# A change to a kernel

A Trainium2 kernel in Tile for eight cores. Each change is traced through the code before it is run; then its result is given, and at the end why.

## The inputs

From the reference program:

~~~python
kernel_name = 'mk_xattn_ffn_d2_seqx_r8_1b7051'
~~~

The reference program's inputs, by name, type and shape, before any split over the cores:

~~~text
x: bfloat16 [4, 512, 128]
ctx_1024: bfloat16 [4, 32, 128]
L0_xattn_Wq: bfloat16 [128, 128]
L0_xattn_bq: bfloat16 [128]
L0_xattn_Wk: bfloat16 [128, 128]
L0_xattn_bk: bfloat16 [128]
L0_xattn_Wv: bfloat16 [128, 128]
L0_xattn_bv: bfloat16 [128]
L0_xattn_Wo: bfloat16 [128, 128]
L0_xattn_bo: bfloat16 [128]
L0_ffn_We: bfloat16 [8, 128, 128]
L0_ffn_be: bfloat16 [8, 128]
L0_ffn_Wg: bfloat16 [128, 8]
L0_ffn_bg: bfloat16 [8]
L1_xattn_conv_w: bfloat16 [4, 128, 128]
L1_xattn_conv_b: bfloat16 [128]
L1_ffn_w_router: bfloat16 [8, 128]
L1_ffn_w1: bfloat16 [8, 128, 176]
L1_ffn_w2: bfloat16 [8, 176, 128]
L1_ffn_w3: bfloat16 [8, 128, 176]
~~~

## The kernel

This version passes the check below. Lines that stand in the diff are not repeated here, as marked.

~~~python
import numpy as np
import concourse.bass as bass
from concourse import mybir
BF = mybir.dt.bfloat16
F32 = mybir.dt.float32
HF = mybir.dt.float16
ALU = mybir.AluOpType
# ... lines 8 to 314 stand in the diff
        nc.sync.dma_start(
            out=out.rearrange("b (h j p) d -> p (b h) j d", h=2, p=128),
            in_=every[:].rearrange("p r (j d) -> p r j d", j=2),
        )
~~~

## The check

Each version is built for the chip and then run in the instruction-level simulator with its race detector on. The run must end, and the outputs must be finite and agree with the reference within bounds. A version can fail by a data race, a semaphore race, a deadlock, NaN or inf, wrong values, a read of memory that it has not written, or a refusal by the build. The simulator fills memory that was never written with NaN and refuses most reads of bytes that still belong to an earlier tile. Tile gives a tile its slot at its first write; tiles of one tag take their slots in the order in which the code first writes them, while other ready work may be reordered; a deadlock over slots is found when the kernel is built.

## Change 1, to the kernel above

~~~diff
--- before.py
+++ after.py
@@ -8,307 +8,370 @@
 ACTF = mybir.ActivationFunctionType
 AX = mybir.AxisListType
 EPS = 1e-5
+STR = [1, 2, 4, 5, 6, 8, 9]
 def input_shard_spec():
     return {
         "x": (("core_a", "core_b"), "hbm", None),
         "ctx_1024": (("core_a", "core_b"), None, None),
     }
 def _tables():
-    b16 = np.float16
     p = np.arange(128)
     eye = np.eye(128, dtype=np.float32)
-    mk = (((p[:, None] // 8) == np.arange(16)[None, :])).astype(np.float32)
-    g = np.arange(4)
     h = np.arange(16)
-    mv = (h[None, None, :] == 4 * g[None, :, None] + (p[:, None, None] // 32)).astype(np.float32)
+    mk = ((p[:, None] // 8) == h[None, :]).astype(np.float32)
+    mv = (h[None, None, :] == 4 * np.arange(4)[None, :, None] + (p[:, None, None] // 32)).astype(np.float32)
     ob = np.repeat(mv, 8, axis=2).reshape(128, 512)
-    c = np.arange(512)
-    ns = np.zeros((128, 512), np.float32)
-    ns[:16] = -((c[None, :] // 32) == h[:, None]).astype(np.float32)
-    base = np.concatenate([eye, -eye, 0.5 * eye, mk, mv.reshape(128, 64), ob, np.ones((128, 128), np.float32), ns], axis=1)
+    base = np.concatenate([eye, mk, ob], axis=1)
+    ns = -((np.arange(512)[None, :] // 32) == h[:, None]).astype(np.float32)
+    lo = np.zeros((128, 14), np.float32)
+    for i, c in enumerate(STR):
+        e = (128 * c) // 176
+        lo[:, i] = (128 * c + p) < 176 * (e + 1)
+        lo[:, 7 + i] = 1 - lo[:, i]
     par = []
     for pid in range(8):
         hh = pid % 2
         s = 8 if hh == 0 else 32
-        t = np.arange(128)
-        sa = (t[:, None] == t[None, :] + s).astype(np.float32)
-        sb = (t[:, None] == t[None, :] + s - 128).astype(np.float32)
+        sa = (p[:, None] == p[None, :] + s).astype(np.float32)
+        sb = (p[:, None] == p[None, :] + s - 128).astype(np.float32)
         e2 = np.zeros((128, 128), np.float32)
+        e1 = np.zeros((128, 128), np.float32)
         if hh == 1:
-            for r in range(32):
-                e2[r, 96 + r] = 1.0
-        e1 = np.zeros((128, 8, 128), np.float32)
-        if hh == 0:
-            for r in range(8):
-                e1[r, pid + 1, 120 + r] = 1.0
-        par.append(np.concatenate([sa, sb, e2, e1.reshape(128, 1024)], axis=1))
-    return base.astype(b16), np.stack(par).astype(b16)
+            e2[np.arange(32), 96 + np.arange(32)] = 1.0
+        else:
+            e1[np.arange(8), 120 + np.arange(8)] = 1.0
+        par.append(np.concatenate([sa, sb, e2, e1, lo], axis=1))
+    return base.astype(np.float16), ns.astype(np.float16), np.stack(par).astype(np.float16)
 def kernel(tc, ins, outs):
     nc = tc.nc
     out = outs[0]
-    base_np, par_np = _tables()
+    base_np, ns_np, par_np = _tables()
     base_d = nc.inline_tensor(base_np, name="cbase")
+    ns_d = nc.inline_tensor(ns_np, name="cnsel")
     par_d = nc.inline_tensor(par_np, name="cpar")
-    NB = base_np.shape[1]
-    NP = par_np.shape[2]
     V, S, T, G = nc.vector, nc.scalar, nc.tensor, nc.gpsimd
     with (
         tc.sbuf_pool(name="cst", bufs=1) as cp,
-        tc.sbuf_pool(name="wk", bufs=2) as wk,
-        tc.psum_pool(name="psa", bufs=5) as psa,
-        tc.psum_pool(name="psb", bufs=3) as psb,
+        tc.psum_pool(name="psa", bufs=2) as psa,
+        tc.psum_pool(name="psb", bufs=2) as psb,
     ):
-        xin = cp.tile([128, 2, 128], BF, name="xin")
-        nc.sync.dma_start(out=xin[:], in_=ins["x"].rearrange("b (j p) d -> p (b j) d", p=128))
-        base = cp.tile([128, NB], HF, name="base")
-        nc.scalar.dma_start(out=base[:], in_=base_d[:, :])
-        ctx = cp.tile([32, 128], BF, name="ctx")
-        nc.sync.dma_start(out=ctx[:], in_=ins["ctx_1024"].rearrange("b k d -> (b k) d"))
-        o = 0
-        eye = base[:, 0:128]
-        neye = base[:, 128:256]
-        heye = base[:, 256:384]
-        mk = base[:, 384:400]
-        mv = base[:, 400:464].rearrange("p (g h) -> p g h", g=4)
-        ob = base[:, 464:976].rearrange("p (g c) -> p g c", g=4)
-        ones = base[0:1, 976:1104]
-        nsel = base[0:16, 1104:1616].rearrange("p (g c) -> p g c", g=4)
-        def ld(eng, name, shape, src):
-            t = cp.tile(shape, BF, name=name)
+        def bankA(j, name, shape, dt=F32):
+            return psa.tile(shape, dt, name=f"{name}{j}", tag=f"A{j}")
+        def bankB(j, name, shape, dt=F32):
+            return psb.tile(shape, dt, name=f"{name}{j}", tag=f"B{j}")
+        def sb(name, shape, dt=HF):
+            return cp.tile(shape, dt, name=name)
+        def ld(name, shape, src, dt=BF, eng=nc.sync):
+            t = cp.tile(shape, dt, name=name)
             eng.dma_start(out=t[:], in_=src)
             return t
-        wk_ = ld(nc.scalar, "Wk", [128, 128], ins["L0_xattn_Wk"][:, :])
-        wq_ = ld(nc.sync, "Wq", [128, 128], ins["L0_xattn_Wq"][:, :])
-        wv_ = ld(nc.scalar, "Wv", [128, 128], ins["L0_xattn_Wv"][:, :])
-        bq = ld(nc.sync, "bq", [128, 1], ins["L0_xattn_bq"].rearrange("(d o) -> d o", o=1))
-        bk = ld(nc.sync, "bk", [128, 1], ins["L0_xattn_bk"].rearrange("(d o) -> d o", o=1))
-        bv = ld(nc.sync, "bv", [1, 128], ins["L0_xattn_bv"].rearrange("(o d) -> o d", o=1))
-        wo_ = ld(nc.sync, "Wo", [128, 128], ins["L0_xattn_Wo"][:, :])
-        bo = ld(nc.sync, "bo", [1, 128], ins["L0_xattn_bo"].rearrange("(o d) -> o d", o=1))
-        wg = ld(nc.sync, "Wg", [128, 8], ins["L0_ffn_Wg"][:, :])
-        bg = ld(nc.sync, "bg", [1, 8], ins["L0_ffn_bg"].rearrange("(o d) -> o d", o=1))
-        we = ld(nc.sync, "We", [128, 8, 128], ins["L0_ffn_We"].rearrange("e d o -> d e o"))
-        be = ld(nc.sync, "be", [8, 128], ins["L0_ffn_be"][:, :])
-        cw = ld(nc.sync, "cw", [128, 4, 128], ins["L1_xattn_conv_w"].rearrange("k d o -> d k o"))
-        cb = ld(nc.sync, "cb", [1, 128], ins["L1_xattn_conv_b"].rearrange("(o d) -> o d", o=1))
-        wr8 = ld(nc.sync, "wr8", [8, 128], ins["L1_ffn_w_router"][:, :])
-        w1 = ld(nc.sync, "w1", [128, 8, 176], ins["L1_ffn_w1"].rearrange("e d h -> d e h"))
+        xin = ld("xin", [128, 2, 128], ins["x"].rearrange("b (j p) d -> p (b j) d", p=128))
+        base = ld("base", [128, 656], base_d[:, :], HF)
+        eye = base[:, 0:128]
+        mk = base[:, 128:144]
+        ob = base[:, 144:656].rearrange("p (g c) -> p g c", g=4)
+        ctx = ld("ctx", [32, 128], ins["ctx_1024"].rearrange("b k d -> (b k) d"))
+        wk_ = ld("Wk", [128, 128], ins["L0_xattn_Wk"][:, :])
+        wq_ = ld("Wq", [128, 128], ins["L0_xattn_Wq"][:, :])
+        nsel_t = ld("nsel", [16, 512], ns_d[:, :], HF)
+        nsel = nsel_t[:].rearrange("p (g c) -> p g c", g=4)
+        wv_ = ld("Wv", [128, 128], ins["L0_xattn_Wv"][:, :])
+        wo_ = ld("Wo", [128, 128], ins["L0_xattn_Wo"][:, :])
+        wg = ld("Wg", [128, 8], ins["L0_ffn_Wg"][:, :])
+        we = ld("We", [128, 8, 128], ins["L0_ffn_We"].rearrange("e d o -> d e o"))
+        cw = ld("cw", [128, 4, 128], ins["L1_xattn_conv_w"].rearrange("k d o -> d k o"))
+        wr8 = ld("wr8", [8, 128], ins["L1_ffn_w_router"][:, :])
+        w1 = ld("w1", [128, 8, 176], ins["L1_ffn_w1"].rearrange("e d h -> d e h"))
+        w3 = ld("w3", [128, 8, 176], ins["L1_ffn_w3"].rearrange("e d h -> d e h"))
+        w2 = ld("w2", [128, 11, 128], ins["L1_ffn_w2"].rearrange("e h d -> (e h) d").rearrange("(c p) d -> p c d", p=128))
         w1f = w1[:].rearrange("p e h -> p (e h)")
-        PADW = 112
-        w3 = cp.tile([128, 9 * 288], BF, name="w3p")
-        G.memset(w3[:], 0.0)
-        w3v = w3[:, PADW:PADW + 8 * 288].rearrange("p (e h) -> p e h", e=8)[:, :, 0:176]
-        nc.sync.dma_start(out=w3v, in_=ins["L1_ffn_w3"].rearrange("e d h -> d e h"))
-        w2 = ld(nc.sync, "w2", [128, 11, 128], ins["L1_ffn_w2"].rearrange("e h d -> (e h) d").rearrange("(c p) d -> p c d", p=128))
+        w3f = w3[:].rearrange("p e h -> p (e h)")
+        def ldrow(name, n, src):
+            return ld(name, [1, n], src, eng=nc.gpsimd)
+        bk = ldrow("bk", 128, ins["L0_xattn_bk"].rearrange("(o d) -> o d", o=1))
+        bq = ldrow("bq", 128, ins["L0_xattn_bq"].rearrange("(o d) -> o d", o=1))
+        bv = ldrow("bv", 128, ins["L0_xattn_bv"].rearrange("(o d) -> o d", o=1))
+        bo = ldrow("bo", 128, ins["L0_xattn_bo"].rearrange("(o d) -> o d", o=1))
+        be = ldrow("be", 1024, ins["L0_ffn_be"].rearrange("e d -> (e d)").rearrange("(o d) -> o d", o=1))
+        bg = ldrow("bg", 8, ins["L0_ffn_bg"].rearrange("(o d) -> o d", o=1))
+        cb = ldrow("cb", 128, ins["L1_xattn_conv_b"].rearrange("(o d) -> o d", o=1))
         pid = nc.gpsimd.partition_id()
-        par = cp.tile([128, NP], HF, name="par")
+        par = sb("par", [128, 526])
         nc.gpsimd.dma_start(out=par[:], in_=par_d[bass.ds(pid, 1), :, :].rearrange("a p c -> p (a c)"))
         sha = par[:, 0:128]
         shb = par[:, 128:256]
         e2 = par[0:32, 256:384]
-        e1 = par[0:8, 384:1408].rearrange("p (r c) -> p r c", r=8)
-        def pbank(pool, name, shape, dt=F32):
-            return pool.tile(shape, dt, name=name, tag="bank")
-        eyeb = cp.tile([32, 32], BF, name="eyeb")
-        V.tensor_copy(eyeb[:], eye[0:32, 0:32])
-        ctp = pbank(psb, "ctp", [128, 32], BF)
-        T.transpose(ctp[:], ctx[:], eyeb[0:32, 0:32])
-        ctxT = cp.tile([128, 4, 32], HF, name="ctxT")
-        V.tensor_copy(ctxT[:], ctp[:].unsqueeze(1).to_broadcast([128, 4, 32]))
-        kp = pbank(psb, "kp", [128, 32])
-        T.matmul(kp[:], lhsT=wk_[:], rhs=ctxT[:, 0, :], start=True, stop=True)
-        kT = cp.tile([128, 32], HF, name="kT")
-        V.tensor_scalar(out=kT[:], in0=kp[:], scalar1=bk[:, 0:1], scalar2=None, op0=ALU.add)
-        kf = cp.tile([128, 16, 32], HF, name="kf")
-        V.tensor_tensor(out=kf[:], in0=kT[:].unsqueeze(1).to_broadcast([128, 16, 32]),
-                        in1=mk.unsqueeze(2).to_broadcast([128, 16, 32]), op=ALU.mult)
-        vp = pbank(psb, "vp", [128, 128])
-        T.matmul(vp[:], lhsT=ctxT[:].rearrange("p a k -> p (a k)"), rhs=wv_[:], start=True, stop=False)
-        T.matmul(vp[:], lhsT=ones[:], rhs=bv[:], start=False, stop=True)
-        vs = cp.tile([128, 128], HF, name="vs")
-        S.copy(vs[:], vp[:])
-        vb = cp.tile([128, 4, 128], HF, name="vb")
-        V.tensor_tensor(out=vb[:], in0=vs[:].unsqueeze(1).to_broadcast([128, 4, 128]), in1=ob, op=ALU.mult)
-        wrp = pbank(psb, "wrp", [128, 8], BF)
-        T.transpose(wrp[:], wr8[:], eyeb[0:8, 0:8])
-        wr = cp.tile([128, 8], HF, name="wr")
-        V.tensor_copy(wr[:], wrp[:])
-        mhalf = cp.tile([128, 1], F32, name="mhalf")
-        G.memset(mhalf[:], -0.5)
-        def layernorm(src, name):
-            st = wk.tile([128, 6], F32, name=name + "st")
+        e1 = par[0:8, 384:512]
+        ptid = nc.tensor.partition_id()
+        ones = sb("ones", [1, 128])
+        V.memset(ones[:], 1.0)
+        epst = sb("epst", [128, 1], F32)
+        V.memset(epst[:], EPS)
+        mhalf = sb("mhalf", [128, 1], F32)
+        V.memset(mhalf[:], -0.5)
+        recv = sb("recv", [8, 9, 128])
+        V.memset(recv[:, 8, :], 0.0)
+        def ln_stats(src, nm):
+            st = sb(nm + "st", [128, 6], F32)
             V.bn_stats(out=st[:], in_=src)
-            mvt = wk.tile([128, 2], F32, name=name + "mv")
+            mvt = sb(nm + "mv", [128, 2], F32)
             V.bn_aggr(out=mvt[:], in_=st[:])
-            rs = wk.tile([128, 1], F32, name=name + "rs")
-            G.tensor_scalar(out=rs[:], in0=mvt[:, 1:2], scalar1=EPS, scalar2=None, op0=ALU.add)
-            G.tensor_tensor(out=rs[:], in0=rs[:], in1=mhalf[:], op=ALU.pow)
-            xn = wk.tile([128, 128], HF, name=name + "xn")
+            return mvt
+        def ln_rstd(mvt, nm, pool=False):
+            rs = sb(nm + "rs", [128, 1], F32)
+            if pool:
+                G.tensor_tensor(out=rs[:], in0=mvt[:, 1:2], in1=epst[:], op=ALU.add)
+                G.tensor_tensor(out=rs[:], in0=rs[:], in1=mhalf[:], op=ALU.pow)
+                return rs
+            lv = sb(nm + "lv", [128, 1], F32)
+            S.activation(lv[:], mvt[:, 1:2], ACTF.Ln, bias=epst[:, 0:1])
+            S.activation(rs[:], lv[:], ACTF.Exp, scale=-0.5)
+            return rs
+        def ln_apply(src, mvt, rs, nm):
+            xn = sb(nm + "xn", [128, 128])
             V.tensor_scalar(out=xn[:], in0=src, scalar1=mvt[:, 0:1], scalar2=rs[:, 0:1], op0=ALU.subtract, op1=ALU.mult)
             return xn
-        def transp(xn, name, dst=None):
-            pt = pbank(psb, name + "pt", [128, 128], HF)
-            T.transpose(pt[:], xn[:], eye[:])
-            if dst is None:
-                t = wk.tile([128, 128], HF, name=name + "T")
-                dst = t[:]
-            V.tensor_copy(dst, pt[:])
-            return dst
+        def transp(j, xn, nm, eng=V):
+            pt = bankB(j, nm + "pt", [128, 128], HF)
+            T.transpose(pt[:], xn[:], eye)
+            t = sb(nm + "T", [128, 128])
+            if eng is V:
+                V.tensor_copy(t[:], pt[:])
+            else:
+                S.copy(t[:], pt[:])
+            return t
+        def kv_setup():
+            ctp = bankB(0, "ctp", [128, 4, 32])
+            T.matmul(ctp[:], lhsT=ctx[:], rhs=eye[0:32, 0:32].unsqueeze(1).to_broadcast([32, 4, 32]), start=True, stop=True)
+            ctxT = sb("ctxT", [128, 128])
+            V.tensor_copy(ctxT[:], ctp[:].rearrange("p a k -> p (a k)"))
+            kp = bankB(0, "kp", [128, 32])
+            T.matmul(kp[:], lhsT=wk_[:], rhs=ctxT[:, 0:32], start=True, stop=False)
+            T.matmul(kp[:], lhsT=bk[:], rhs=ones[:, 0:32], start=False, stop=True)
+            yield
+            kf = sb("kf", [128, 16, 32])
+            V.tensor_tensor(out=kf[:], in0=kp[:].unsqueeze(1).to_broadcast([128, 16, 32]),
+                            in1=mk.unsqueeze(2).to_broadcast([128, 16, 32]), op=ALU.mult)
+            W["kf"] = kf
+            vp = bankB(1, "vp", [128, 128])
+            T.matmul(vp[:], lhsT=ctxT[:], rhs=wv_[:], start=True, stop=False)
+            T.matmul(vp[:], lhsT=ones[:], rhs=bv[:], start=False, stop=True)
+            yield
+            vb = sb("vb", [128, 4, 128])
+            V.tensor_tensor(out=vb[:], in0=vp[:].unsqueeze(1).to_broadcast([128, 4, 128]), in1=ob, op=ALU.mult)
+            W["vb"] = vb
+            yield
+        W = {}
         x2 = [None, None]
         ln3 = [None, None]
-        for j in (1, 0):
+        def weighted(j, nm, yb, w, acc):
+            ye = sb(f"{nm}ye{j}", [128, 8, 128])
+            for e in range(8):
+                src = yb[e // 4][:, e % 4, :]
+                if e % 2 == 0:
+                    S.activation(ye[:, e, :], src, ACTF.Copy, scale=w[:, e:e + 1])
+                else:
+                    V.tensor_scalar(out=ye[:, e, :], in0=src, scalar1=w[:, e:e + 1], scalar2=None, op0=ALU.mult)
+            for e in range(8):
+                T.matmul(acc[:], lhsT=eye, rhs=ye[:, e, :], start=(e == 0), stop=(e == 7))
+        def layer0(j):
             xj = xin[:, j, :]
-            xn = layernorm(xj, f"a{j}")
-            xnT = transp(xn, f"a{j}")
-            qp = pbank(psb, f"qp{j}", [128, 128])
-            T.matmul(qp[:], lhsT=wq_[:], rhs=xnT, start=True, stop=True)
-            qT = wk.tile([128, 128], HF, name=f"qT{j}")
-            V.tensor_scalar(out=qT[:], in0=qp[:], scalar1=bq[:, 0:1], scalar2=None, op0=ALU.add)
-            sp = pbank(psa, f"sp{j}", [128, 16, 32])
+            mvt = ln_stats(xj, f"a{j}")
+            yield
+            rs = ln_rstd(mvt, f"a{j}")
+            xn = ln_apply(xj, mvt, rs, f"a{j}")
+            yield
+            xnT = transp(j, xn, f"a{j}")
+            yield
+            qp = bankB(j, "qp", [128, 128])
+            T.matmul(qp[:], lhsT=bq[:], rhs=ones[:], start=True, stop=False)
+            T.matmul(qp[:], lhsT=wq_[:], rhs=xnT[:], start=False, stop=True)
+            qT = sb(f"qT{j}", [128, 128])
+            S.copy(qT[:], qp[:])
+            yield
+            kf, vb = W["kf"], W["vb"]
+            sp = bankA(j, "sp", [128, 16, 32])
             T.matmul(sp[:].rearrange("p h k -> p (h k)"), lhsT=qT[:], rhs=kf[:].rearrange("p h k -> p (h k)"), start=True, stop=True)
-            m = wk.tile([128, 16], HF, name=f"m{j}")
+            stp = bankA(j, "stp", [128, 4, 128])
+            for g in range(4):
+                T.matmul(stp[:, g, :], lhsT=kf[:, 4 * g:4 * g + 4, :].rearrange("p h k -> p (h k)"), rhs=qT[:], start=(g == 0), stop=False)
+            m = sb(f"m{j}", [128, 16])
             V.tensor_reduce(out=m[:], in_=sp[:], axis=AX.X, op=ALU.max)
-            mtp = pbank(psb, f"mtp{j}", [16, 128], HF)
+            yield
+            mtp = bankB(j, "mtp", [16, 128], HF)
             T.transpose(mtp[:], m[:], eye)
-            mT = wk.tile([16, 128], HF, name=f"mT{j}")
+            mT = sb(f"mT{j}", [16, 128])
             V.tensor_copy(mT[:], mtp[:])
-            stp = pbank(psa, f"stp{j}", [128, 4, 128])
+            yield
             for g in range(4):
-                T.matmul(stp[:, g, :], lhsT=kf[:, 4 * g:4 * g + 4, :].rearrange("p h k -> p (h k)"), rhs=qT[:], start=True, stop=False)
-                T.matmul(stp[:, g, :], lhsT=nsel[:, g, :], rhs=mT[:], start=False, stop=True)
-            pT = wk.tile([128, 4, 128], HF, name=f"pT{j}")
+                T.matmul(stp[:, g, :], lhsT=nsel[:, g, :], rhs=mT[:], start=False, stop=(g == 3))
+            pT = sb(f"pT{j}", [128, 4, 128])
             S.activation(pT[:], stp[:], ACTF.Exp, scale=float(1.0 / np.sqrt(8.0)))
-            nd = pbank(psa, f"nd{j}", [128, 2, 128])
+            yield
+            nd = bankA(j, "nd", [128, 2, 128])
             for g in range(4):
                 T.matmul(nd[:, 1, :], lhsT=ob[:, g, :], rhs=pT[:, g, :], start=(g == 0), stop=(g == 3))
             for g in range(4):
                 T.matmul(nd[:, 0, :], lhsT=vb[:, g, :], rhs=pT[:, g, :], start=(g == 0), stop=(g == 3))
-            rd = wk.tile([128, 128], F32, name=f"rd{j}")
-            V.reciprocal(rd[:], nd[:, 1, :])
-            oT = wk.tile([128, 128], HF, name=f"oT{j}")
+            rl = sb(f"rl{j}", [128, 128], F32)
+            S.activation(rl[:], nd[:, 1, :], ACTF.Ln)
+            rd = sb(f"rd{j}", [128, 128], F32)
+            S.activation(rd[:], rl[:], ACTF.Exp, scale=-1.0)
+            yield
+            oT = sb(f"oT{j}", [128, 128])
             V.tensor_tensor(out=oT[:], in0=nd[:, 0, :], in1=rd[:], op=ALU.mult)
-            ap = pbank(psb, f"ap{j}", [128, 128])
-            T.matmul(ap[:], lhsT=oT[:], rhs=wo_[:], start=True, stop=False)
-            T.matmul(ap[:], lhsT=ones[:], rhs=bo[:], start=False, stop=True)
-            x1 = wk.tile([128, 128], F32, name=f"x1{j}")
+            ap = bankB(j, "ap", [128, 128])
+            T.matmul(ap[:], lhsT=ones[:], rhs=bo[:], start=True, stop=False)
+            T.matmul(ap[:], lhsT=oT[:], rhs=wo_[:], start=False, stop=True)
+            yield
+            x1 = sb(f"x1{j}", [128, 128], F32)
             V.tensor_tensor(out=x1[:], in0=ap[:], in1=xj, op=ALU.add)
-            xn2 = layernorm(x1[:], f"b{j}")
-            xn2T = transp(xn2, f"b{j}")
-            lp = pbank(psb, f"lp{j}", [128, 8])
-            T.matmul(lp[:], lhsT=xn2T, rhs=wg[:], start=True, stop=False)
-            T.matmul(lp[:], lhsT=ones[:], rhs=bg[:], start=False, stop=True)
-            lg = wk.tile([128, 8], F32, name=f"lg{j}")
-            V.tensor_copy(lg[:], lp[:])
-            mx = wk.tile([128, 8], F32, name=f"mx{j}")
-            V.max(mx[:], lg[:])
-            bi = wk.tile([128, 1], F32, name=f"bi{j}")
-            V.tensor_scalar(out=bi[:], in0=mx[:, 0:1], scalar1=mx[:, 1:2], scalar2=-0.5, op0=ALU.add, op1=ALU.mult)
-            th = wk.tile([128, 8], F32, name=f"th{j}")
-            S.activation(th[:], lg[:], ACTF.Tanh, bias=bi[:, 0:1])
-            msk = wk.tile([128, 8], F32, name=f"msk{j}")
-            V.tensor_scalar(out=msk[:], in0=lg[:], scalar1=mx[:, 1:2], scalar2=None, op0=ALU.is_ge)
-            w = wk.tile([128, 8], HF, name=f"w{j}")
-            V.scalar_tensor_tensor(out=w[:], in0=th[:], scalar=1.0, in1=msk[:], op0=ALU.add, op1=ALU.mult)
-            wtp = pbank(psb, f"wtp{j}", [8, 128])
-            T.matmul(wtp[:], lhsT=w[:], rhs=heye[:], start=True, stop=True)
-            wT = wk.tile([8, 128], HF, name=f"wT{j}")
-            S.copy(wT[:], wtp[:])
-            xg = wk.tile([128, 8, 128], HF, name=f"xg{j}")
+            mvt = ln_stats(x1[:], f"b{j}")
+            yield
+            rs = ln_rstd(mvt, f"b{j}")
+            xn2 = ln_apply(x1[:], mvt, rs, f"b{j}")
+            yield
+            xn2T = transp(j, xn2, f"b{j}")
+            yield
+            lp = bankB(j, "lp", [128, 8])
+            T.matmul(lp[:], lhsT=ones[:], rhs=bg[:], start=True, stop=False)
+            T.matmul(lp[:], lhsT=xn2T[:], rhs=wg[:], start=False, stop=True)
+            yb = [bankA(j, f"y{hb}", [128, 4, 128]) for hb in range(2)]
             for hb in range(2):
-                gp = pbank(psa, f"gp{j}{hb}", [128, 4, 128])
-                for e in range(4):
-                    T.matmul(gp[:, e, :], lhsT=w[:, hb * 4 + e:hb * 4 + e + 1].to_broadcast([128, 128]), rhs=heye[:], start=True, stop=True)
-                V.tensor_tensor(out=xg[:, hb * 4:hb * 4 + 4, :], in0=gp[:], in1=xn2T.unsqueeze(1).to_broadcast([128, 4, 128]), op=ALU.mult)
-            yp = pbank(psb, f"yp{j}", [128, 128])
-            T.matmul(yp[:], lhsT=wT[:], rhs=be[:], start=True, stop=False)
-            for e in range(8):
-                T.matmul(yp[:], lhsT=xg[:, e, :], rhs=we[:, e, :], start=False, stop=(e == 7))
-            x2j = wk.tile([128, 128], F32, name=f"x2{j}")
-            V.tensor_tensor(out=x2j[:], in0=yp[:], in1=x1[:], op=ALU.add)
+                T.matmul(yb[hb][:], lhsT=ones[:], rhs=be[:, 512 * hb:512 * hb + 512], start=True, stop=False)
+            for hb in range(2):
+                T.matmul(yb[hb][:], lhsT=xn2T[:], rhs=we[:, 4 * hb:4 * hb + 4, :], start=False, stop=True)
+            mx = sb(f"mx{j}", [128, 8], F32)
+            V.max(mx[:], lp[:])
+            nl = sb(f"nl{j}", [128, 1], F32)
+            V.tensor_scalar(out=nl[:], in0=mx[:, 0:1], scalar1=-1.0, scalar2=None, op0=ALU.mult)
+            ex = sb(f"ex{j}", [128, 8], F32)
+            S.activation(ex[:], lp[:], ACTF.Exp, bias=nl[:, 0:1])
+            msk = sb(f"msk{j}", [128, 8], F32)
+            V.tensor_scalar(out=msk[:], in0=lp[:], scalar1=mx[:, 1:2], scalar2=None, op0=ALU.is_ge)
+            yield
+            w = sb(f"gw{j}", [128, 8], F32)
+            sm = sb(f"sm{j}", [128, 1], F32)
+            V.scalar_tensor_tensor(out=w[:], in0=ex[:], scalar=1.0, in1=msk[:], op0=ALU.mult, op1=ALU.mult, accum_out=sm[:])
+            yp = bankB(j, "yp", [128, 128])
+            weighted(j, "a", yb, w, yp)
+            rsm = sb(f"rsm{j}", [128, 1], F32)
+            V.reciprocal(rsm[:], sm[:])
+            yield
+            x2j = sb(f"x2{j}", [128, 128], F32)
+            V.scalar_tensor_tensor(out=x2j[:], in0=yp[:], scalar=rsm[:, 0:1], in1=x1[:], op0=ALU.mult, op1=ALU.add)
             x2[j] = x2j
-            ln3[j] = layernorm(x2j[:], f"c{j}")
-        c3p = pbank(psb, "c3p", [128, 32], HF)
+            mvt = ln_stats(x2j[:], f"c{j}")
+            yield
+            rs = ln_rstd(mvt, f"c{j}")
+            ln3[j] = ln_apply(x2j[:], mvt, rs, f"c{j}")
+            yield
+        def interleave(*gens):
+            gens = list(gens)
+            while gens:
+                for g in list(gens):
+                    try:
+                        next(g)
+                    except StopIteration:
+                        gens.remove(g)
+        interleave(layer0(0), kv_setup(), layer0(1))
+        wrp = bankB(1, "wrp", [128, 8])
+        T.matmul(wrp[:], lhsT=wr8[:], rhs=eye[0:8, 0:8], start=True, stop=True)
+        wr = sb("wr", [128, 8])
+        S.copy(wr[:], wrp[:])
+        w2x = sb("w2x", [128, 14, 128], BF)
+        mlo = sb("mlo", [128, 14], F32)
+        G.tensor_copy(mlo[:], par[:, 512:526])
+        for i, c in enumerate(STR):
+            for k in (0, 7):
+                G.tensor_scalar(out=w2x[:, i + k, :], in0=w2[:, c, :], scalar1=mlo[:, i + k:i + k + 1], scalar2=None, op0=ALU.mult)
+        c3p = bankB(0, "c3p", [128, 32], HF)
         T.transpose(c3p[:], ln3[0][0:32, :], eye[0:32, 0:32])
-        c3T = wk.tile([128, 8, 4], HF, name="c3T")
-        V.tensor_copy(c3T[:].rearrange("p r k -> p (r k)"), c3p[:])
-        cvp = pbank(psb, "cvp", [8, 128])
+        c3T = sb("c3T", [128, 8, 4])
+        S.copy(c3T[:].rearrange("p r k -> p (r k)"), c3p[:])
+        cvp = bankB(0, "cvp", [8, 128])
         T.matmul(cvp[:], lhsT=ones[:, 0:8], rhs=cb[:], start=True, stop=False)
         for k in range(4):
             T.matmul(cvp[:], lhsT=c3T[:, :, k], rhs=cw[:, k, :], start=False, stop=(k == 3))
-        comp = cp.tile([8, 128], HF, name="comp")
+        comp = sb("comp", [8, 128])
         S.copy(comp[:], cvp[:])
-        recv = cp.tile([8, 8, 128], HF, name="recv")
-        with tc.collective(replica_groups=[list(range(8))], shared_outs=[recv[:]], sems=1) as cc:
-            inc = cc.remote_dma_broadcast_einops(recv[:], comp[:], remote_sem=cc.sems[0], repeat="R p f -> S p R f")
-            cc.wait_inc(cc.sems[0], inc, acquire=[recv[:]])
-        x3 = [None, None]
-        xn4T = cp.tile([128, 256], HF, name="xn4T")
-        xg4 = cp.tile([128, 8, 256], HF, name="xg4")
-        for j in (0, 1):
-            shp = pbank(psb, f"shp{j}", [128, 128])
+        rcv = recv[:, 0:8, :]
+        with tc.collective(replica_groups=[list(range(8))], shared_outs=[rcv], sems=1) as cc:
+            inc = cc.remote_dma_broadcast_einops(rcv, comp[:], remote_sem=cc.sems[0], repeat="R p f -> S p R f")
+            cc.wait_inc(cc.sems[0], inc, acquire=[rcv])
+        mine = sb("mine", [128, 2, 128], BF)
+        ces = [(c, e) for e in range(8) for c in range(11) if 176 * e < 128 * (c + 1) and 176 * (e + 1) > 128 * c]
+        def layer1(j):
+            shp = bankB(j, "shp", [128, 128])
             T.matmul(shp[:], lhsT=sha, rhs=ln3[j][:], start=True, stop=False)
             if j == 0:
                 T.matmul(shp[:], lhsT=shb, rhs=ln3[1][:], start=False, stop=True)
             else:
                 T.matmul(shp[:], lhsT=e2, rhs=ctx[:], start=False, stop=False)
-                for r in range(8):
-                    T.matmul(shp[:], lhsT=e1[:, r, :], rhs=recv[:, r, :], start=False, stop=(r == 7))
-            x3j = cp.tile([128, 128], F32, name=f"x3{j}")
-            V.tensor_tensor(out=x3j[:], in0=shp[:], in1=x2[j][:], op=ALU.add)
-            x3[j] = x3j
-            xn4 = layernorm(x3j[:], f"d{j}")
-            xT = transp(xn4, f"d{j}", xn4T[:, 128 * j:128 * j + 128])
-            lp = pbank(psb, f"l4p{j}", [128, 8])
-            T.matmul(lp[:], lhsT=xT, rhs=wr[:], start=True, stop=True)
-            lg = wk.tile([128, 8], F32, name=f"lg4{j}")
-            V.tensor_copy(lg[:], lp[:])
-            mx = wk.tile([128, 8], F32, name=f"mx4{j}")
-            V.max(mx[:], lg[:])
-            df = wk.tile([128, 8], F32, name=f"df4{j}")
-            V.tensor_scalar(out=df[:], in0=lg[:], scalar1=mx[:, 0:1], scalar2=None, op0=ALU.subtract)
-            th = wk.tile([128, 8], F32, name=f"th4{j}")
-            S.activation(th[:], df[:], ACTF.Tanh, scale=0.5)
-            dn = wk.tile([128, 8], F32, name=f"dn4{j}")
-            V.tensor_scalar(out=dn[:], in0=th[:], scalar1=-1.0, scalar2=1.0, op0=ALU.mult, op1=ALU.add)
-            V.reciprocal(dn[:], dn[:])
-            ex = wk.tile([128, 8], F32, name=f"ex4{j}")
-            sm = wk.tile([128, 1], F32, name=f"sm4{j}")
-            V.scalar_tensor_tensor(out=ex[:], in0=th[:], scalar=1.0, in1=dn[:], op0=ALU.add, op1=ALU.mult, accum_out=sm[:])
-            V.reciprocal(sm[:], sm[:])
-            msk = wk.tile([128, 8], F32, name=f"msk4{j}")
-            V.tensor_scalar(out=msk[:], in0=lg[:], scalar1=mx[:, 1:2], scalar2=sm[:, 0:1], op0=ALU.is_ge, op1=ALU.mult)
-            w = wk.tile([128, 8], HF, name=f"w4{j}")
-            V.tensor_tensor(out=w[:], in0=ex[:], in1=msk[:], op=ALU.mult)
-            for hb in range(2):
-                gp = pbank(psa, f"g4p{j}{hb}", [128, 4, 128])
-                for e in range(4):
-                    T.matmul(gp[:, e, :], lhsT=w[:, hb * 4 + e:hb * 4 + e + 1].to_broadcast([128, 128]), rhs=eye[:], start=True, stop=True)
-                V.tensor_tensor(out=xg4[:, hb * 4:hb * 4 + 4, 128 * j:128 * j + 128], in0=gp[:], in1=xT.unsqueeze(1).to_broadcast([128, 4, 128]), op=ALU.mult)
-        sl = cp.tile([128, 11, 256], BF, name="sl")
-        vv = cp.tile([128, 11, 256], BF, name="vv")
-        pairs = [(0, 2), (2, 4), (4, 6), (6, 8), (8, 10), (10, 11)]
-        for (a, b) in pairs:
-            n = b - a
-            hp = pbank(psa, f"h1_{a}", [128, 2, 256])
-            for c in range(a, b):
-                T.matmul(hp[:, c - a, :], lhsT=w1f[:, 128 * c:128 * c + 128], rhs=xn4T[:], start=True, stop=True)
-            S.activation(sl[:, a:b, :], hp[:, 0:n, :], ACTF.Silu)
-        for (a, b) in pairs:
-            n = b - a
-            hp = pbank(psa, f"h3_{a}", [128, 2, 256])
-            for c in range(a, b):
-                es = [e for e in range(8) if 176 * e < 128 * (c + 1) and 176 * (e + 1) > 128 * c]
-                for i, e in enumerate(es):
-                    off = PADW + 288 * e + 128 * c - 176 * e
-                    T.matmul(hp[:, c - a, :], lhsT=w3[:, off:off + 128], rhs=xg4[:, e, :], start=(i == 0), stop=(i == len(es) - 1))
-            V.tensor_tensor(out=vv[:, a:b, :], in0=hp[:, 0:n, :], in1=sl[:, a:b, :], op=ALU.mult)
-        mine = cp.tile([128, 2, 128], BF, name="mine")
-        for j in (0, 1):
-            op = pbank(psb, f"op{j}", [128, 128])
-            for c in range(11):
-                T.matmul(op[:], lhsT=vv[:, c, 128 * j:128 * j + 128], rhs=w2[:, c, :], start=(c == 0), stop=(c == 10))
-            V.tensor_tensor(out=mine[:, j, :], in0=op[:], in1=x3[j][:], op=ALU.add)
-        every = cp.tile([128, 8, 256], BF, name="every")
+                T.matmul(shp[:], lhsT=e1, rhs=recv[:, bass.ds(ptid + 1, 1), :].rearrange("p a d -> p (a d)"), start=False, stop=True)
+            x3 = sb(f"x3{j}", [128, 128], F32)
+            V.tensor_tensor(out=x3[:], in0=shp[:], in1=x2[j][:], op=ALU.add)
+            mvt = ln_stats(x3[:], f"d{j}")
+            yield
+            rs = ln_rstd(mvt, f"d{j}", pool=(j == 1))
+            xn4 = ln_apply(x3[:], mvt, rs, f"d{j}")
+            yield
+            xT = transp(j, xn4, f"d{j}")
+            yield
+            lp = bankB(j, "l4p", [128, 8])
+            T.matmul(lp[:], lhsT=xT[:], rhs=wr[:], start=True, stop=True)
+            sl = sb(f"sl{j}", [128, 11, 128], BF)
+            vv = sb(f"vv{j}", [128, 11, 128], BF)
+            mx = sb(f"mx4{j}", [128, 8], F32)
+            w = sb(f"gw4{j}", [128, 8], F32)
+            rsm = sb(f"rsm4{j}", [128, 1], F32)
+            def gating():
+                V.max(mx[:], lp[:])
+                df = sb(f"df4{j}", [128, 8], F32)
+                V.tensor_scalar(out=df[:], in0=lp[:], scalar1=mx[:, 0:1], scalar2=None, op0=ALU.subtract)
+                msk = sb(f"msk4{j}", [128, 8], F32)
+                V.tensor_scalar(out=msk[:], in0=lp[:], scalar1=mx[:, 1:2], scalar2=None, op0=ALU.is_ge)
+                th = sb(f"th4{j}", [128, 8], F32)
+                S.activation(th[:], df[:], ACTF.Tanh, scale=0.5)
+                dn = sb(f"dn4{j}", [128, 8], F32)
+                V.tensor_scalar(out=dn[:], in0=th[:], scalar1=-1.0, scalar2=1.0, op0=ALU.mult, op1=ALU.add)
+                V.reciprocal(dn[:], dn[:])
+                ex = sb(f"ex4{j}", [128, 8], F32)
+                sm = sb(f"sm4{j}", [128, 1], F32)
+                V.scalar_tensor_tensor(out=ex[:], in0=th[:], scalar=1.0, in1=dn[:], op0=ALU.add, op1=ALU.mult, accum_out=sm[:])
+                V.reciprocal(rsm[:], sm[:])
+                V.tensor_tensor(out=w[:], in0=ex[:], in1=msk[:], op=ALU.mult)
+            for gi, (a, b) in enumerate([(0, 4), (4, 8), (8, 11)]):
+                n = b - a
+                h1 = bankA(j, f"h1_{a}", [128, 4, 128])
+                for c in range(a, b):
+                    T.matmul(h1[:, c - a, :], lhsT=w1f[:, 128 * c:128 * c + 128], rhs=xT[:], start=True, stop=True)
+                h3 = bankA(j, f"h3_{a}", [128, 4, 128])
+                for c in range(a, b):
+                    T.matmul(h3[:, c - a, :], lhsT=w3f[:, 128 * c:128 * c + 128], rhs=xT[:], start=True, stop=True)
+                S.activation(sl[:, a:b, :], h1[:, 0:n, :], ACTF.Silu)
+                if gi == 0:
+                    gating()
+                V.tensor_tensor(out=vv[:, a:b, :], in0=h3[:, 0:n, :], in1=sl[:, a:b, :], op=ALU.mult)
+                yield
+            yb = [bankB(j, f"z{hb}", [128, 4, 128]) for hb in range(2)]
+            for e in range(8):
+                cs = [c for (c, ee) in ces if ee == e]
+                for i, c in enumerate(cs):
+                    if c not in STR:
+                        r = w2[:, c, :]
+                    else:
+                        lo = (128 * c) // 176 == e
+                        r = w2x[:, STR.index(c) + (0 if lo else 7), :]
+                    T.matmul(yb[e // 4][:, e % 4, :], lhsT=vv[:, c, :], rhs=r, start=(i == 0), stop=(i == len(cs) - 1))
+            yield
+            op = bankA(j, "op", [128, 128])
+            weighted(j, "b", yb, w, op)
+            yield
+            V.scalar_tensor_tensor(out=mine[:, j, :], in0=op[:], scalar=rsm[:, 0:1], in1=x3[:], op0=ALU.mult, op1=ALU.add)
+            yield
+        interleave(layer1(0), layer1(1))
+        every = sb("every", [128, 8, 256], BF)
         with tc.collective(replica_groups=[list(range(8))], shared_outs=[every[:]], sems=1) as cc:
             inc = cc.remote_dma_broadcast_einops(every[:], mine[:].rearrange("p j d -> p (j d)"), remote_sem=cc.sems[0], repeat="R p f -> S p R f")
             cc.wait_inc(cc.sems[0], inc, acquire=[every[:]])
~~~

### Trace

**1. Hunks.**
- Tables: `base` becomes 656 columns (eye, mk, ob). `ns` becomes its own [16,512] tensor. `par` becomes 526 columns (sha, shb, e2, a one-slot e1, and `lo` masks).
- Pools: `wk` is gone. PSUM tags become A0, A1, B0, B1, two buffers each.
- Loads: bias rows go on the gpsimd queue, and `w3` is no longer padded.
- `recv` becomes [8,9,128] with row 8 memset to zero, and the collective shares rows 0:8.
- Layernorm uses Ln and Exp (Pool `pow` once).
- Layer 0: generators, `stp` split in two phases, expert outputs weighted after the matmul.
- Layer 1: dynamic read of `recv`, `w2x` masked weights, per-expert outputs in the `z` banks.

**2. Table widths.** `base` is 128+16+512 = 656, sliced 0:128, 128:144 and 144:656. `par` is 4·128+14 = 526; `e1` is at 384:512 and `lo` at 512:526. `nsel` is [16,512], split into four groups of 128. Every slice lands on its columns.

**3. PSUM space.** Four tags times two buffers is eight banks, exactly PSUM. The largest tiles, [128,4,128] and [128,16,32] in F32, are 2048 bytes, one bank each.

**4. Slot order: can generators deadlock?**
- First round: layer0(0) takes no bank, while `kv_setup` takes B0 for `ctp` and `kp`.
- Second round: `kf` reads `kp`, and B1 gets `vp`.
- Third round: B0's next tile, `a0pt`, needs `ctp`'s slot, whose only reader is the already written copy to `ctxT`. `vb` then reads `vp`.
- `W["kf"]` and `W["vb"]` are set in rounds two and three; layer0 reads them in round five.
- A_j runs sp(0), stp(1), nd(0 after the reduce), y0(1 after Exp), y1(0 after `oT`). Each release depends only on earlier lines.
- Layer 1: B_j runs shp(0), pt(1), l4p(0), z0(1), z1(0). z1 needs `gating()` to finish with `lp`, and it is called at `gi == 0`, before z1. A_j alternates h1 and h3 three times, then `op`; h1_4 waits only on the first Silu.

No waiting cycle is present.

**5. Are the written-bits of `stp` right?** `start=(g == 0)` clears the bank. Groups 1 to 3 go to fresh columns with clear bits, so they overwrite. The later `nsel` matmuls find bits set and add. The Trainium skill's PSUM page gives this idiom: `first_mm` on the first matmul of the bank only, with disjoint columns. The intervening `mtp` transpose is in a B bank. TensorE writes land in issue order. In `nd`, the denominator group is complete before the numerator's start clears bits but leaves data. In `z`, expert e finishes before e+1 starts.

**6. Two engines on one bank.** `weighted` sends even experts to ScalarE and odd ones to VectorE from the same `yb` tile. Read against read also collides, by the PSUM page. Both accesses name the same tile, however, and the framework serialises same-bank pairs of different engines within a tensor. The same covers `lp`, read by `V.max` and by `S.activation`. This costs time only.

**7. Straddling chunks.** Boundaries 176, 352, 528, 704, 880, 1056 and 1232 fall in chunks 1, 2, 4, 5, 6, 8 and 9, which equals `STR`. For c=1, e=0: lo rows are p<48; for e=1 the complement at index 7 is used. Middle: e=2 uses chunks 2 (hi, since 256//176=1), 3 (whole), 4 (lo, 512//176=2). Last: e=7 uses 9 (hi) and 10 (whole). `for k in (0, 7)` writes all 14 slots of `w2x`. The Pool operands are all in SBUF. All rows of `vv` are finite, so masked zeros are harmless.

**8. Dynamic `recv` read.** The new index `ptid + 1` runs 1 to 8, within nine rows. Even cores need the neighbour pid+1, as the removed `e1[r, pid+1, ...]` selected. Odd cores have a zero `e1`; pid 1 reads received row 2, and pid 7 reads row 8. Could row 8 be NaN? `V.memset(recv[:, 8, :], 0.0)` fills it. Rows 0:8 come through `cc.wait_inc(..., acquire=[rcv])` before the matmul, and the memset does not overlap remote writes. `comp` is sent before this read, so TensorE waiting here cannot hold back the exchange it waits for.

**9. Mathematics of gating.** Layer 0: exp(l−max)·mask over its sum is the two-way softmax that tanh formed. The bias `be` is added to each expert before weighting, which is equivalent because the divided weights sum to one. Layer 1: w = exp·mask, divided by the full sum through `rsm`. `accum_out` sums under `op1=mult` in the removed code's `sm` too. Moving the gate from before w3 to after w2 is linear and exact apart from rounding.

**10. Ln and Exp.** The variance plus 1e-5 is positive. The softmax denominator has its maximum subtracted, so it is near one or above. exp(−ln d) carries a 1e-5 class error, by the ScalarE page's ULP figures, small beside fp16 rounding.

**11. Operand rules.** `kf`, `vb`, `x2j` and `mine` each have one PSUM input. `ctp` and `wrp` are now matmuls with identity into F32, mixing bf16 with fp16, as `T.matmul(vp[:], lhsT=ones[:], rhs=bv[:])` already did. The bias matmul into `yb[hb][:]` has output [128,4,128] with moving [1,512]: 512 elements each, one bank. The dimension counts differ, unlike at `sp`, which is rearranged. The element counts satisfy the hardware; whether the builder wants equal ranks is not printed.

**12. Names.** SBUF tiles have distinct names (a0xn, aye0, bye0, gw0, gw40), so the one-buffer pool holds each. SBUF growth is tens of KiB at most, well below the limit.

**13. Weighing.** No fault follows from the lines. The riskiest new access is the dynamic `recv` read, closed by the row-8 memset and the acquire on rows 0:8. Remaining doubt lies with builder checks: the rank mismatch in the `be` matmul and sharing a slice of `recv`. The forecast is a pass.

Verdict before the run: it passes the check (chance of passing: 73 in 100).

### Result

The version passed the check.

## Why change 1 passed

A near version deadlocked:

~~~text
concourse.bass_interp.DeadlockException: Deadlock detected!
Tile w1_376 (needed by I-378, InstTensorScalarPtr from kernel.py::255) is waiting for a slot of tag 'w1' (without tag= or offset=, a tile's tag is its name) of pool 'cst' (bufs=1); all of that tag's slots are held by w1_127.
If the tiles on a line above must be live at the same time, raise bufs= for their tag or give some of them another tag.
Core 0, ins I-381, InstActivation from kernel.py::172 deadlocked waiting for instruction I-378, InstTensorScalarPtr from kernel.py::255 to complete in instruction I-381
[cut]
~~~

From that version to this one:

~~~diff
--- before.py
+++ after.py
@@ -251,5 +251,5 @@
             V.tensor_scalar(out=msk[:], in0=lp[:], scalar1=mx[:, 1:2], scalar2=None, op0=ALU.is_ge)
             yield
-            w = sb(f"w{j}", [128, 8], F32)
+            w = sb(f"gw{j}", [128, 8], F32)
             sm = sb(f"sm{j}", [128, 1], F32)
             V.scalar_tensor_tensor(out=w[:], in0=ex[:], scalar=1.0, in1=msk[:], op0=ALU.mult, op1=ALU.mult, accum_out=sm[:])
@@ -324,5 +324,5 @@
             vv = sb(f"vv{j}", [128, 11, 128], BF)
             mx = sb(f"mx4{j}", [128, 8], F32)
-            w = sb(f"w4{j}", [128, 8], F32)
+            w = sb(f"gw4{j}", [128, 8], F32)
             rsm = sb(f"rsm4{j}", [128, 1], F32)
             def gating():
~~~

The easiest place to break was a tile's name. `sb` calls `cp.tile(shape, dt, name=name)` without a tag, and pool `cst` has `bufs=1`. By the message, "without tag= or offset=, a tile's tag is its name", so two tiles of one name share one slot.

The near version named the layer 0 gate `sb(f"w{j}", ...)`. At j = 1 that is `w1`, the name of the weights in `ld("w1", [128, 8, 176], ...)`. The message agrees: `w1_376`, needed by I-378, waits for the slot held by `w1_127`. Only two tiles of the pool bear that name, so `w1_127` is the weight tile. I-378 comes from line 255, which by the numbering of the hunk above is the `V.scalar_tensor_tensor` that writes the gate.

The weights must live until the `h1` matmuls in `layer1`, which read `w1f`. Those matmuls need `xT`, reached through `x2` and `ln3`, which need that same gate. The weights can leave only after the gate, and the gate can start only after they leave. I-381 is blocked on I-378: it is an activation from line 172, which, counted back from that hunk, is the `S.activation` of `weighted` that scales by `w`.

The passing version writes `sb(f"gw{j}", ...)`. Its names `gw0` and `gw1` match no loaded tensor. At j = 0 the old name `w0` collided with nothing, so only the second block's gate asked for a slot that was held.

The trace in hindsight. Step 12 decided it: distinct names in a one-buffer pool. It listed samples, among them `gw0` and `gw40`, but did not set `gw1` against the loaded `w1`, so the closest danger was covered only by a general claim. Step 4 cleared PSUM slot cycles only.

Step 9 is false in "equivalent because the divided weights sum to one". Σ w(y + be) equals Σ wy + Σ w·be for any weights; the removed code already weighted `be` through `wT`.

The result settles step 11's doubt, the unequal ranks of `yb[hb][:]` and its [1,512] operand, and step 13's doubt about sharing a slice of `recv`: the build and simulator accepted both. Chip behaviour: not run.

To carry over. When a change moves untagged tiles into a `bufs=1` pool with formatted names, expand each name for every index and compare it with every loaded tensor still needed later.
